# A change to a kernel

A Trainium2 kernel in raw Bass. Each change is traced through the code before it is run; then its result is given, and at the end why.

## The inputs

From the reference program:

~~~python
kernel_name = 'mk_sandwich_d1_jaxref_r4_25b501'
~~~

The reference program's inputs, by name, type and shape:

~~~text
L0_attn_hidden_states: float32 [16, 512, 256]
L0_attn_Wq: float32 [256, 256]
L0_attn_bq: float32 [256]
L0_attn_Wk: float32 [256, 256]
L0_attn_bk: float32 [256]
L0_attn_Wv: float32 [256, 256]
L0_attn_bv: float32 [256]
L0_ffn_ln_gamma: float32 [256]
L0_ffn_ln_beta: float32 [256]
L0_ffn_abel_w: float32 [256, 256]
L0_ffn_abel_b: float32 [256]
L0_ffn_moe_gate_w: float32 [256, 8]
L0_ffn_moe_gate_b: float32 [8]
L0_ffn_ew1: float32 [8, 256, 512]
L0_ffn_eb1: float32 [8, 512]
L0_ffn_ew2: float32 [8, 512, 256]
L0_ffn_eb2: float32 [8, 256]
L0_ffn_gens: float32 [3, 256, 256]
L0_ffn_gc_w: float32 [512, 1]
L0_ffn_gc_b: float32 [1]
~~~

## The kernel

This version passes the check below. Parts that the changes do not touch are left out, as marked.

~~~python
from contextlib import ExitStack
import concourse.bass as bass
from concourse import mybir
F32 = mybir.dt.float32
BF16 = mybir.dt.bfloat16
I32 = mybir.dt.int32
U32 = mybir.dt.uint32
ALU = mybir.AluOpType
ACT = mybir.ActivationFunctionType
AX_X = mybir.AxisListType.X
P = 128
EPS = 1e-5
HEADS, DH, BLK = 16, 16, 64
ORDER = [1, 2, 0, 7, 3, 4, 5, 6]
MEETS = [[(0, 320)], [(0, 512)], [(64, 448)], [(128, 256), (320, 512)]]
NT = len(MEETS)
CHUNKS = [
    [(1, 0, 0, 512)],
    [(0, 0, 0, 320), (2, 320, 64, 256)],
    [(2, 0, 256, 448), (3, 192, 128, 256), (3, 320, 320, 512)],
]
NCH = len(CHUNKS)
RUNS = [(0, 1, 2), (2, 0, 1), (3, 7, 1), (4, 3, 2), (6, 5, 2)]
Q_PART = [0, 0, 1, 1, 0, 2]
K_PART = [0, 1, 0, 1, 2, 0]
NGRP = len(Q_PART)
MASK_ROW = NGRP * DH
N_MASK = 4
N_MAX = 2
MAX_ROW = P - N_MAX
K_SCORE = MAX_ROW
K_EXP = MAX_ROW + N_MAX
BIG = 1e30
HOLES = [((1, 5), (3,)), ((2, 6), (4,)), ((3,), (1, 5)), ((4,), (2, 6))]
GROUP = 4
NG = HEADS // GROUP
UNITS = HEADS * NCH
QUADS = UNITS // GROUP
NPB = 8
B_FROM = 3
def tile(ap, t):
    return ap[:, t * P:(t + 1) * P]
def constants():
    import numpy as np
    q = np.zeros((K_EXP - MASK_ROW, 8 * BLK), np.float32)
    k = np.zeros((K_EXP - MASK_ROW, 8 * BLK), np.float32)
    for r, (left, right) in enumerate(HOLES):
        for pos, blk in enumerate(ORDER):
            cols = slice(pos * BLK, (pos + 1) * BLK)
            if blk in left:
                q[r, cols] = 1.0
            if blk in right:
                k[r, cols] = -BIG
    k[MAX_ROW - MASK_ROW:] = -1.0
    return q, k, np.eye(P, dtype=np.float32)
NE = 8
TOPK = 2
RT = 256
TB = 4
NROT = 3
HALVINGS = 8
SERIES = [6, 30, 120, 360, 720]
SERIES_FIRST = 1
V_QUADS = 2
ABEL_AT = {2: (0, 1), 3: (2, 3)}
ROT_AT = {4: 0, 5: 1, 6: 2}
TANH_AT = 4
RANK_AT = 5
NORM_CTX, NORM_X = 5, 6
DEST_AT = 6
STATS_AT = 8
SCATTER_AT = (0, 8, 9, 10)
TURN_XN = [8, 10]
PLUS_AT = 7
R_AT = (8, 9, 10)
W2_AT = range(8)
Z_BANK, RANK_BANK, R_BANK = (0, 1), 3, 3
def routed_sizes(tokens):
    region = tokens + RT
    tiles = (TOPK * tokens + NE * (RT - 1)) // RT
    return region, tiles + -tiles % 4
def ffn_constants(tokens):
    import numpy as np
    region, tiles = routed_sizes(tokens)
    before = np.triu(np.ones((P, P), np.float32), 1)
    wide = np.concatenate([np.arange(NE), np.arange(NE) * region, np.arange(tiles)]).astype(np.float32)
    p = np.arange(P)[:, None]
    batch, j = np.divmod(np.arange(tokens // P), TB)
    row = batch * TB * P + p * TB + j
    pad = tokens + np.arange(RT // P) * P + p
    return np.concatenate([np.eye(P, dtype=np.float32), before, np.broadcast_to(wide, (P, wide.size)),
                           row.astype(np.float32), pad.astype(np.float32)], 1)
def wait(eng, s, value):
    if not isinstance(value, int) or value > 0:
        eng.wait_ge(s, value)
def plain(eng):
    eng.nop(nofuse=True)
class Shape:
    def __init__(self, a):
        self.B, self.S, self.D = a["x"].shape
        self.NTOK = self.S // P
        self.KC = self.D // P
        self.TILES = self.B * self.NTOK
        self.TOKENS = self.TILES * P
        self.F = a["ew1"].shape[2]
        self.FC = self.F // P
        self.REGION, self.RTILES = routed_sizes(self.TOKENS)
        self.RB = RT // P
        self.ZW = self.D + NE + 1
        self.YW = self.D + 1
        self.AW = self.D + 1 + NE
        assert self.D == HEADS * DH and self.S == 8 * BLK and self.NTOK == TB
        assert self.RTILES == 4 * self.B + 8 and self.B == 2 * HALVINGS and self.FC == 4
class Kept:
    def __init__(self, nc, ctx, z):
        def sb(name, shape, dt=F32):
            return ctx.enter_context(nc.sbuf_tensor(name, shape, dt))
        def rows(name, shape):
            return nc.dram_tensor(name, shape, F32, kind="Internal").ap()
        self.z_rows = rows("z_rows", [NE * z.REGION + RT, z.ZW])
        self.y_rows = rows("y_rows", [z.TOKENS + RT, z.YW])
        self.abel_rows = rows("abel_rows", [z.TOKENS, z.D])
        self.base_rows = rows("base_rows", [z.TOKENS, z.D])
        self.x1_rows = rows("x1_rows", [z.TOKENS, z.D])
        self.eb2_spill = rows("eb2_spill", [NE, z.D])
        at = 2 * P + 2 * NE
        self.cst = sb("cst", [P, at + z.RTILES + z.TILES + z.RB])
        self.ident, self.numbers = self.cst[:, 0:P], self.cst[:, 2 * P:2 * P + NE]
        self.first_row, self.tile_no = self.cst[:, 2 * P + NE:at], self.cst[:, at:at + z.RTILES]
        self.token_row = self.cst[:, at + z.RTILES:at + z.RTILES + z.TILES]
        self.pad_row = self.cst[:, at + z.RTILES + z.TILES:]
        self.affine = sb("affine", [P, 2, z.KC])
        self.mv1 = sb("mv1", [P, z.TILES, 2])
        self.rstd1 = sb("rstd1", [P, z.TILES])
        self.abel_dot = sb("abel_dot", [P, z.TILES])
        self.neg_half = sb("neg_half", [P, z.NTOK])
        self.table = sb("table", [P, 2, z.RTILES], I32)
        self.tail = sb("tail", [P, NE], I32)
    def of_batches(self, rows, z):
        return rows[0:z.TOKENS, :].rearrange("(b p j) d -> b p j d", j=z.NTOK, p=P)
def front(nc, outer, a, z, kept, w1, w2, b1, b2):
    B, S, D, NTOK, KC, FC, RB = z.B, z.S, z.D, z.NTOK, z.KC, z.FC, z.RB
    ZW, YW, AW = z.ZW, z.YW, z.AW
    x = a["x"]
    ctx = ExitStack()
    with ctx:
        def sb(name, shape, dt=F32):
            return ctx.enter_context(nc.sbuf_tensor(name, shape, dt))
        def ps(name, shape, dt=F32):
            return ctx.enter_context(nc.psum_tensor(name, shape, dt))
        def sem(name):
            return outer.enter_context(nc.semaphore(name))
        wqkv = sb("wqkv", [P, KC, 3 * D])
        bqk_sb = sb("bqk_sb", [P, 4])
        bv_sb = sb("bv_sb", [P, 2, D])
        ident_sb = sb("ident_sb", [P, P])
        xin = [sb(f"xin{i}", [P, NTOK, D]) for i in range(2)]
        x1 = sb("x1", [P, NTOK, D])
        stat = sb("stat", [P, NTOK, 6])
        mv = sb("mv", [P, NTOK, 2])
        veps = sb("veps", [P, NTOK])
        rstd = sb("rstd", [P, NTOK])
        xn = sb("xn", [P, NTOK, D])
        xnT = sb("xnT", [P, KC, S])
        split = sb("split", [P, 4, 3, S], BF16)
        resid = sb("resid", [P, 2, S])
        rows_sb = resid
        def stack_of(mem):
            flat = mem[:, :, :, :].rearrange("p a b c -> p (a b c)").bitcast(BF16)
            two = flat.rearrange("p (t h s) -> p t h s", t=2, h=HEADS)
            return two[:, 0], two[:, 1]
        stacks = [stack_of(w2), stack_of(w1)]
        qst, kst = [q for q, _ in stacks], [k for _, k in stacks]
        vaug = [b2[:, :, :].rearrange("p e d -> p (e d)").rearrange("p (t h e) -> p t h e", t=NT, h=HEADS),
                sb("vaug1", [P, NT, HEADS, 32])[:, :, :, :]]
        mx = sb("mx", [P, NT * HEADS])
        mrow = sb("mrow", [NT * HEADS, N_MAX, P], BF16)
        pexp = sb("pexp", [P, NPB, S])
        ctxT = sb("ctxT", [P, NG, S])
        rden = sb("rden", [P, 2, HEADS])
        ctxn = sb("ctxn", [P, NTOK, D])
        cstat = sb("cstat", [P, NTOK, 6])
        cmv = sb("cmv", [P, NTOK, 2])
        cveps = sb("cveps", [P, NTOK])
        crstd = sb("crstd", [P, NTOK])
        shift = sb("x_shift", [P, NTOK])
        cshift = sb("ctx_shift", [P, NTOK])
        wab = sb("wab", [P, KC, AW])
        bias_ab = sb("bias_ab", [P, AW])
        before = sb("before", [P, P], BF16)
        ones = sb("ones", [P, P], BF16)
        zb = [sb(f"z{i}", [P, NTOK, ZW]) for i in range(2)]
        pre = [sb(f"pre{i}", [P, NTOK, AW]) for i in range(2)]
        zT = sb("zT", [P, KC, S])
        st1 = sb("st1", [P, NTOK, 6])
        mv0 = sb("mv0", [P, NTOK, 2])
# ... lines 197 to 223 left out
        tb = late[:, 6 * D:6 * D + 4 * z.RTILES].rearrange("p (n t) -> p n t", n=4)
# ... lines 225 to 227 left out
        scT = [ps(f"scT{i}", [P, S]) for i in range(2)]
        pv = ps("pv", [P, S])
        turn = ps("turn", [P, S])
        spill = nc.dram_tensor("split_spill", [2, 4, P, 3, S], BF16, kind="Internal").ap()
        s_const = sem("s_const")
        g_load = sem("g_load")
        r_load = sem("r_load")
        g_weights = sem("g_weights")
        s_rows = sem("s_rows")
        s_vpad = sem("s_vpad")
        g_init = sem("g_init")
        s_xin = [sem(f"s_xin{i}") for i in range(2)]
        s_xr = sem("s_xr")
        s_bn = sem("s_bn")
        s_stat = sem("s_stat")
        s_veps = sem("s_veps")
        s_rstd = sem("s_rstd")
        s_shift = sem("s_shift")
        s_xn = sem("s_xn")
        s_xt = sem("s_xt")
        s_xnT = sem("s_xnT")
        w_full = [sem(f"w_full{i}") for i in range(4)]
        w_free = [sem(f"w_free{i}") for i in range(4)]
        s_part1 = sem("s_part1")
        s_part2 = sem("s_part2")
        s_split = sem("s_split")
        s_spill = [sem(f"s_spill{i}") for i in range(4)]
        s_stack = [sem(f"s_stack{i}") for i in range(2)]
        s_m1 = sem("s_m1")
        s_mrow = sem("s_mrow")
        s_sc = sem("s_sc")
        s_exp = sem("s_exp")
        s_pv = sem("s_pv")
        s_ctxT = sem("s_ctxT")
        s_turn = sem("s_turn")
        s_rden = sem("s_rden")
        s_ctxn = sem("s_ctxn")
        s_cbn = sem("s_cbn")
        s_cstat = sem("s_cstat")
        s_cveps = sem("s_cveps")
        s_crstd = sem("s_crstd")
        s_cshift = sem("s_cshift")
        s_cln = sem("s_cln")
        s_x1 = sem("s_x1")
        s_x1st = sem("s_x1st")
        g_st = sem("g_st")
        g_mv = sem("g_mv")
        g_mv1 = sem("g_mv1")
        g_ve = sem("g_ve")
        g_rs = sem("g_rs")
        g_z = sem("g_z")
        g_best = sem("g_best")
        g_bi = sem("g_bi")
        g_lead = sem("g_lead")
        g_bf = sem("g_bf")
        g_hot = sem("g_hot")
        g_chosen = sem("g_chosen")
        g_bsum = sem("g_bsum")
        g_carry = sem("g_carry")
        g_tanh = sem("g_tanh")
        g_share = sem("g_share")
        g_weighed = sem("g_weighed")
        g_zw = sem("g_zw")
        g_zi = sem("g_zi")
        g_pick = sem("g_pick")
        g_df = sem("g_df")
        g_dest = sem("g_dest")
        g_scat = [sem(f"g_scat{i}") for i in range(2)]
        g_abel = sem("g_abel")
        g_abst = sem("g_abst")
        r_v = sem("r_v")
        r_plus = sem("r_plus")
        r_w2 = [sem(f"r_w2{i}") for i in range(2)]
        r_eb = sem("r_eb")
        g_tail = sem("g_tail")
        g_zero = sem("g_zero")
        g_table = sem("g_table")
        g_t = sem("g_t")
        N_CONST, N_LOAD, N_INIT = 6, 6, 7
        LOADS = len(RUNS) * 16
        SCATTERS = NTOK * TOPK * 16
        block = ctx.enter_context(nc.Block())
        def steps(eng, step):
            for s in range(6):
                step(s, s % 2, s // 2)
            with eng.Fori(3, B // 2 - 1) as i:
                step(2 * i, 0, i)
                step(2 * i + 1, 1, i)
            for s in range(B - 2, B + 3):
                step(s, s % 2, s // 2)
        def here(s, lag):
            return not isinstance(s, int) or 0 <= s - lag < B
        def fill(q, n):
            units = [(h, t) for h in range(HEADS) for t in range(NT)]
            some = units[max(q - B_FROM, 0) * len(units) // (QUADS - B_FROM):
                         max(q - B_FROM + 1, 0) * len(units) // (QUADS - B_FROM)]
            third = -(-len(some) // 3)
            return some[(n - 1) * third:n * third]
        def uses_of(s):
            banks = [[] for _ in range(4)]
            if s < 0:
                for n in range(SERIES_FIRST):
                    for i in range(NROT):
                        banks[i].append(("series", n))
                return banks
            if here(s, 0):
                for m in range(4):
                    banks[(2 + m) % 4].append("project")
            if here(s, 3):
                for k in range(KC):
                    banks[Z_BANK[k]].append("z")
            for q in range(QUADS):
                if here(s, 0):
                    if q < V_QUADS:
                        banks[2 + q].append("value")
                    for n in range(1, GROUP):
                        for h, t in fill(q, n):
                            banks[t].append(("max", h))
                if s == 0 and q == V_QUADS - 1:
                    for n in range(SERIES_FIRST, len(SERIES) + 1):
                        for i in range(NROT):
                            banks[i].append(("series", n))
                if here(s, 3):
                    for j in ABEL_AT.get(q, ()):
                        banks[j].append("abel")
                if 0 < s <= B and q in ROT_AT:
                    banks[ROT_AT[q]].append("rot")
                if here(s, 3) and q == RANK_AT:
                    banks[RANK_BANK].append("rank")
                if s == B and q in R_AT:
                    banks[R_BANK].append(("R", R_AT.index(q)))
                if s > B and q in W2_AT:
                    for half in range(FC // 2):
                        if q % 2 == s % 2:
                            banks[2 + half].append(("w2", q // 2, half))
            if here(s, 0):
                banks[0].append("turn")
            if s == B + 2:
                banks[2].append("eb2")
                banks[3].append("total")
            return banks
        USES = {s: uses_of(s) for s in range(-1, B + 3)}
        SAME = 4
        def upto(s, w, what):
            if isinstance(s, int):
                return sum(len(USES[r][w]) for r in range(-1, s)) + USES[s][w].index(what)
            return (s - SAME) * len(USES[SAME][w]) + upto(SAME, w, what)
        def full(eng, s, w, what):
            eng.wait_ge(w_full[w], upto(s, w, what) + 1)
        def freed(eng, s, w, what):
            eng.wait_ge(w_free[w], upto(s, w, what) + 1)
        def load_x(sp, dst, b, done):
            for pos, blk, n in RUNS:
                lo = pos % 2 * BLK
                sp.dma_start(dst[lo:lo + n * BLK, pos // 2, :], x[b, blk * BLK:(blk + n) * BLK, :]).then_inc(done, 16)
        def loads_of(b, par):
            return (b + 2 - par) // 2
        def s_is(s, n):
            return isinstance(s, int) and s == n
        def rot_of(s, par):
            if isinstance(s, int) and not 0 < s <= B:
                return None
            return "product" if par else "turned"
        @block.sync
        def _(sp):
            load_x(sp, xin[0], 0, s_xin[0])
            sp.dma_start(ident_sb[:, :], a["ident"]).then_inc(s_const, 16)
            sp.dma_start(wqkv[:, :, :], a["wqkvT"].rearrange("(k p) o -> p k o", p=P)).then_inc(s_const, 16)
            sp.dma_start(bqk_sb[:, :], a["bqk"]).then_inc(s_const, 16)
            sp.dma_start(bv_sb[:, :, :], a["bv_rep"]).then_inc(s_const, 16)
            sp.dma_start(rows_sb[MASK_ROW:K_EXP, 0, :], a["qrows"]).then_inc(s_const, 16)
            sp.dma_start(rows_sb[MASK_ROW:K_EXP, 1, :], a["krows"]).then_inc(s_const, 16)
# ... lines 400 to 436 left out
            def step(s, par, i):
# ... lines 438 to 493 left out
            steps(sp, step)
# ... lines 495 to 502 left out
            sp.dma_start(kept.z_rows[pad:pad + RT, :].rearrange("(r p) d -> p r d", p=P), zero).then_inc(g_tail, 16)
            sp.wait_ge(g_table, 1)
            for e in range(NE):
                row = sp.value_load(kept.tail[0:1, e:e + 1], min_val=e * z.REGION, max_val=e * z.REGION + z.TOKENS)
                sp.dma_start(kept.z_rows[bass.ds(row, RT), :].rearrange("(r p) d -> p r d", p=P), zero)\
# ... lines 508 to 513 left out
        def _(pe):
# ... lines 515 to 655 left out
            def experts_out(s, q):
# ... lines 657 to 661 left out
                for half in range(FC // 2):
# ... lines 663 to 670 left out
            def step(s, par, i):
# ... lines 672 to 730 left out
            steps(pe, step)
# ... lines 732 to 741 left out
        def _(act):
# ... lines 743 to 801 left out
            def step(s, par, i):
                proj, attend, finish, routes = here(s, 0), here(s, 1), here(s, 2), here(s, 3)
                if here(s, 4):
                    abel(s - 4, par)
                if proj:
                    first_part(s, 0)
                    for m in range(1, 4):
                        first_part(s, m)
                        second_part(s, m - 1)
                    second_part(s, 3)
                if routes:
                    for k in range(KC):
                        evac_z(s, s - 3, k)
                for q in range(QUADS):
                    for n in range(GROUP):
                        if attend:
                            exps(s - 1, q, n)
                        if q == NORM_CTX and finish:
                            norm_ctx(s - 2, n)
                        if q == NORM_X and (not isinstance(s, int) or s + 1 < B):
                            norm_x(s + 1, 1 - par, n)
                    if attend and q > 0 and q % NCH == 0:
                        evac_ctx(s - 1, q // NCH - 1)
                    if routes and q == TANH_AT:
                        tanh(s - 3)
                    if q in TURN_XN and (not isinstance(s, int) or s + 1 < B):
                        evac_xnT(s + 1, TURN_XN.index(q))
                    if s_is(s, 0) and q == V_QUADS - 1:
                        for r in range(NROT):
                            copy_rot(0, r, ("series", len(SERIES)), gET[:, r])
                    if q in ROT_AT and rot_of(s, par) == "turned":
                        copy_rot(s, ROT_AT[q], "rot", gET[:, ROT_AT[q]])
                    if s_is(s, B) and q in R_AT:
                        n = R_AT.index(q)
                        copy_rot(B, R_BANK, ("R", n), prod[:, n])
                    if isinstance(s, int) and s > B and q in W2_AT and q % 2 == s % 2:
                        n = q // 2
                        for half in range(FC // 2):
                            copy_rot(s, 2 + half, ("w2", n, half),
                                     w2[:, 4 * (s - B - 1) + n, 2 * half:2 * half + 2, :])
                if proj:
                    first_max(s)
                if attend:
                    evac_ctx(s - 1, NG - 1)
# ... lines 846 to 850 left out
            steps(act, step)
# ... lines 852 to 855 left out
        def _(dve):
# ... lines 857 to 889 left out
            nc.vector.tensor_scalar(gA[:, :, :, :], gA[:, :, :, :], 0.5 ** HALVINGS, None, ALU.mult).then_inc(r_v, 1)
            nc.vector.tensor_scalar(gAT[:, :, :, :], gAT[:, :, :, :], 0.5 ** HALVINGS, None, ALU.mult).then_inc(r_v, 1)
# ... lines 892 to 1018 left out
            def step(s, par, i):
# ... lines 1020 to 1082 left out
            steps(dve, step)
# ... lines 1084 to 1098 left out
            link(nc.vector.tensor_scalar(cnt[:, 4, :], count_f, float(RT - 1), None, ALU.add))
            link(nc.vector.tensor_copy(cnt_i[:, 0, :], cnt[:, 4, :]))
            link(nc.vector.tensor_scalar(cnt_i[:, 1, :], cnt_i[:, 0, :], RT.bit_length() - 1, None,
# ... lines 1102 to 1116 left out
            link(nc.vector.tensor_scalar(row, row, float(RT), None, ALU.mult))
# ... lines 1118 to 1126 left out
        def _(pool):
# ... lines 1128 to 1170 left out
            def step(s, par, i):
                if here(s, 0):
                    for m in range(4):
                        third_part(s, m)
                if not isinstance(s, int) or s + 1 < B:
                    ln1(s + 1)
                if here(s, 2):
                    b = s - 2
                    inverse(b, s_cstat, NTOK, cmv[:, :, 1], cveps, s_cveps, crstd, s_crstd)
                    residual(b)
                if isinstance(s, int) and s > B and here(s, 2):
                    normed(s - 2, par, i - 1)
                if here(s, 3):
                    scatter(s, s - 3, 1 - par)
                if here(s, 2) and (not isinstance(s, int) or s <= B):
                    normed(s - 2, par, i - 1)
            ln1(0)
            pool.wait_ge(g_init, N_INIT)
            steps(pool, step)
            for i in range(2):
                pool.wait_ge(g_scat[i], (B // 2) * SCATTERS)
def experts(nc, outer, a, z, kept, w1, w2, b1, b2, xs):
    B, D, NTOK, KC, F, FC, RB = z.B, z.D, z.NTOK, z.KC, z.F, z.FC, z.RB
    ZW, YW, RTILES = z.ZW, z.YW, z.RTILES
    largest = NE * z.REGION
    exp_ctx = ExitStack()
    with exp_ctx:
# ... lines 1198 to 1203 left out
        b1c = [sb(f"b1c{i}", [P, FC]) for i in range(2)]
        inT = [sb(f"inT{i}", [P, KC, RT]) for i in range(2)]
        hT = [sb(f"hT{i}", [P, FC, RT]) for i in range(2)]
# ... lines 1207 to 1219 left out
        in_ps = [ebank(f"in_ps{i}", KC * RT) for i in range(2)]
        h_ps = [ebank(f"h_ps{i}", FC * RT) for i in range(2)]
# ... lines 1222 to 1230 left out
        e_h = sem("e_h")
        e_hT = sem("e_hT")
# ... lines 1233 to 1247 left out
        def tiles(eng, step):
            for t in range(4):
                step(t, t, 0)
            with eng.Fori(1, B) as i:
                for n in range(4):
                    step(4 * i + n, n, i)
            for t in range(4 * B, RTILES):
                step(t, t % 4, t // 4)
        def there(t):
            return not isinstance(t, int) or t < RTILES
        def batch_here(i):
            return not isinstance(i, int) or i < B
        def lookup(eng, which, t, largest):
            return eng.value_load(kept.table[0:1, which, bass.ds(t, 1)], min_val=0, max_val=largest)
        @block.sync
        def _(sp):
            def load(t, n, i):
# ... lines 1265 to 1268 left out
                sp.dma_start(rows_in[n][:, :, :], kept.z_rows[bass.ds(row, RT), :].rearrange("(r p) d -> p r d", p=P))\
                  .then_inc(e_in[n], 16)
            def step(t, n, i):
                if n == 0 and (not isinstance(i, int) or i <= B):
                    wait(sp, e_base, i * NTOK)
                    if not isinstance(i, int) or i > 0:
                        sp.dma_start(kept.of_batches(kept.base_rows, z)[i - 1], base_out[:, :, :]).then_inc(e_bst, 16)
                    if batch_here(i):
                        wait(sp, e_bdot, i * NTOK)
                        sp.dma_start(abel_in[:, :, :], kept.of_batches(kept.abel_rows, z)[i]).then_inc(e_ab, 16)
                        sp.dma_start(xs[:, i, :, :], kept.of_batches(kept.x1_rows, z)[i]).then_inc(e_x1, 16)
                if there(t + AHEAD):
                    load(t + AHEAD, n, i + 1)
# ... lines 1282 to 1284 left out
            tiles(sp, step)
            sp.wait_ge(e_bst, 16 * B)
        @block.scalar
        def _(act):
            def gelu(t, par):
                act.wait_ge(e_b1, t + 1)
                wait(act, e_o, t - 1)
                for f in range(FC):
                    if f % 2 == 0:
                        act.wait_ge(e_h, t * (FC // 2) + f // 2 + 1)
                    nc.scalar.activation(hT[par][:, f, :], h_ps[par][:, f * RT:(f + 1) * RT], ACT.Gelu,
# ... lines 1296 to 1303 left out
            def step(t, n, i):
                if there(t + 1):
                    gelu(t + 1, 1 - n % 2)
                scale(t, n)
            gelu(0, 0)
            tiles(act, step)
        @block.gpsimd
        def _(pool):
# ... lines 1312 to 1323 left out
            def step(t, n, i):
                if there(t + 2):
                    rows_of(t + 2, (n + 2) % 4, i + n // 2)
                add(t, n)
            for t in range(2):
                rows_of(t, t, 0)
            tiles(pool, step)
            pool.wait_ge(e_added, RTILES * RB * 16)
        @block.tensor
        def _(pe):
            def turn_rows(t, n, i):
                pe.wait_ge(e_in[n], (i + 1) * 16)
                wait(pe, e_inT, (t - 1) * KC)
                for k in range(KC):
                    for r in range(RB):
                        ins = nc.tensor.transpose(in_ps[n % 2][:, k * RT + r * P:k * RT + (r + 1) * P],
                                                  rows_in[n][:, r, k * P:(k + 1) * P], kept.ident)
                ins.then_inc(e_turned, 1)
            def hidden(t, par):
                pe.wait_ge(e_w1, t + 1)
                pe.wait_ge(e_inT, (t + 1) * KC)
                wait(pe, e_hT, (t - 1) * FC)
                for f in range(FC):
                    for k in range(KC):
                        ins = nc.tensor.matmul(h_ps[par][:, f * RT:(f + 1) * RT], w1c[par][:, k, f * P:(f + 1) * P],
# ... lines 1349 to 1351 left out
            def result(t, par):
                e = lookup(pe, 0, t, NE - 1)
                wait(pe, e_out, t - 1)
                for r in range(RB):
                    for f in range(FC):
                        if r == 0:
                            pe.wait_ge(e_hT, t * FC + f + 1)
                        ins = nc.tensor.matmul(o_ps[par][:, r * D:(r + 1) * D], hT[par][:, f, r * P:(r + 1) * P],
                                               w2[:, bass.ds(e, 1), f, :].rearrange("p o d -> p (o d)"),
                                               start=(f == 0), stop=(f == FC - 1))
                ins.then_inc(e_o, 1)
            def step(t, n, i):
                if there(t + 1):
                    hidden(t + 1, 1 - n % 2)
                if there(t + 2):
                    turn_rows(t + 2, (n + 2) % 4, i + n // 2)
                result(t, n % 2)
# ... lines 1369 to 1371 left out
            tiles(pe, step)
        @block.vector
        def _(dve):
            def weights(t, n, i):
                e = lookup(dve, 0, t, NE - 1)
                par = n % 2
                wait(dve, e_h, (t - 1) * (FC // 2))
                nc.vector.tensor_copy(w1c[par][:, :, :], w1[:, bass.ds(e, 1), :, :].rearrange("p o k f -> p (o k) f"))\
                  .then_inc(e_w1, 1)
                wait(dve, e_hT, (t - 1) * FC)
# ... lines 1382 to 1387 left out
            def scale_rows(t, par):
                dve.wait_ge(e_turned, t + 1)
                for k in range(KC):
                    nc.vector.tensor_scalar(inT[par][:, k, :], in_ps[par][:, k * RT:(k + 1) * RT],
# ... lines 1392 to 1431 left out
            def step(t, n, i):
                if there(t + 2):
                    weights(t + 2, (n + 2) % 4, i + n // 2)
                    scale_rows(t + 2, n % 2)
                add_bias(t, n % 2)
                if batch_here(i):
                    base_part(i, n)
# ... lines 1439 to 1442 left out
            tiles(dve, step)
            dve.wait_ge(e_adot, B)
def last(nc, outer, a, z, kept, xs, out):
    B, D, NTOK, YW = z.B, z.D, z.NTOK, z.YW
# ... lines 1447 to 1580 left out
def sandwich_kernel(nc, a):
    z = Shape(a)
    with ExitStack() as outer:
# ... lines 1584 to 1587 left out
        w2 = weight("w2", [P, NE, z.FC, z.D])
        b1 = weight("b1", [P, NE, z.FC])
# ... lines 1590 to 1594 left out
def kernel(**inputs):
# ... lines 1596 to 1601 left out
    B, S, D = x.shape
# ... lines 1603 to 1632 left out
~~~

## The check

Each version is built for the chip and then run in the instruction-level simulator with its race detector on. The run must end, and the outputs must be finite and agree with the reference within bounds. A version can fail by a data race, a semaphore race, a deadlock, NaN or inf, wrong values, a read of memory that it has not written, or a refusal by the build. The simulator fills memory that was never written with NaN and refuses most reads of bytes that still belong to an earlier tile.

## Change 1, to the kernel above

~~~diff
--- before.py
+++ after.py
@@ -55,7 +55,7 @@
     return q, k, np.eye(P, dtype=np.float32)
 NE = 8
 TOPK = 2
-RT = 256
+RT = 128
 TB = 4
 NROT = 3
 HALVINGS = 8
@@ -110,7 +110,7 @@
         self.YW = self.D + 1
         self.AW = self.D + 1 + NE
         assert self.D == HEADS * DH and self.S == 8 * BLK and self.NTOK == TB
-        assert self.RTILES == 4 * self.B + 8 and self.B == 2 * HALVINGS and self.FC == 4
+        assert self.RTILES % 4 == 0 and self.RTILES >= 4 * self.B + 4 and self.B == 2 * HALVINGS and self.FC == 4
 class Kept:
     def __init__(self, nc, ctx, z):
         def sb(name, shape, dt=F32):
~~~

### Trace

1. The diff, in order.
 - `RT = 256` becomes `128`. It touches `routed_sizes`, `RB`, the constants, the DRAM rows `z_rows`/`y_rows`, `table`, `zero`, the shift by `RT.bit_length() - 1`, and `in_ps`, `h_ps`, `inT`, `hT`, `o_ps`.
 - The assert on `RTILES` becomes a multiple of 4 and at least `4 * B + 4`.

2. Sizes. The assert gives B = 16, D = 256, NTOK = 4, KC = 2, FC = 4, TOKENS = 8192.
 - Before: region 8448, tiles (16384 + 2040) // 256 = 71, rounded to 72, RB = 2.
 - After: region 8320, tiles (16384 + 1016) // 128 = 135, rounded to 136, RB = 1. The new assert holds: 136 % 4 = 0 and 136 >= 68.

3. Does `tiles` still visit every tile? The first trips are t = 0..3. `Fori(1, 16)` gives t = 4i + n, 4..63. The unrolled tail runs t = 64..135 with i = 16..33. `batch_here(i)` is false from 16, and the sync step's batch part stops after `i <= B`, so base, abel and x1 are not indexed past batch 15. `there(t + 2)` ends the lookahead at 136. This closes.

4. Routing arithmetic. `cnt` adds `RT - 1` = 127 and shifts by 128.bit_length() - 1 = 7, which is division by 128. `row * RT` stays an exact integer. The worst sum of ceilings is 135 tiles, within 136. Constants use the same `routed_sizes`. Tail zeroing at a row of at most e * 8320 + 8192 writes 128 rows and ends at the region's edge. These formulas agree.

5. Does `tb = late[:, 6 * D:6 * D + 4 * z.RTILES]` still fit? It ends at column 1536 + 544 = 2080, formerly 1824. The declaration of `late` is left out, so its width cannot be settled.

6. `in_ps` is `KC * RT` = 256 fp32, 1024 bytes, formerly a full 2048-byte bank. `ebank` is left out, so whether two such buffers share a bank is open. Within one buffer, `scale_rows` waits for `e_turned` at t + 1, raised after the last transpose, and the refill waits for `(t - 1) * KC` on `e_inT`. One buffer alone is ordered.

7. `h_ps` is `FC * RT`. Before, it was 1024 fp32 = 4096 bytes: f = 0, 1 in the first bank, f = 2, 3 in the second. Now it is 512 fp32 = 2048 bytes: columns 0, 128, 256, 384 for f = 0..3. Placed on a bank boundary, all four lie in one bank.

8. Is the gelu read still apart from the PE writes? The reader is:
 `if f % 2 == 0: act.wait_ge(e_h, t * (FC // 2) + f // 2 + 1)`
 - t = 0: f = 0 waits for 1, f = 2 waits for 2.
 - t = 10: 21 and 22.
 - t = 135: 271 and 272.
 `e_h` thus counts two halves per tile; DVE's `wait(dve, e_h, (t - 1) * (FC // 2))` uses the same count. The increment itself is in the lines left out after the matmul, but two per tile means the first comes once f = 0, 1 are done.

9. After that first increment PE goes on to f = 2 at columns 256..383. The waits printed in `hidden`, on `e_w1`, `e_inT` and `e_hT` at `(t - 1) * FC`, all stand before the f loop. None makes PE hold f = 2 until ACT has read f = 0 and 1. ACT reads columns 0..255 with `nc.scalar.activation(hT[par][:, f, :], h_ps[par]...)`.
 For t = 0, at `e_h` = 1, the ACT read of f = 0 and the PE write of f = 2 touch the same bank on the same 128 partitions. Bytes differ, but the Trainium skill's PSUM page states that a TensorE write and a ScalarE access to one bank and quadrant collide even on disjoint columns, and that guarding must be by bank. With RT = 256 the half count matched the bank border; now it does not.

10. Could another placement rescue it? If the 2048 bytes straddled two banks through packing, other buffers would share those banks with less ordering still. Accumulation itself is sound: the f groups follow each other, so a start flag clears no open group.

11. `result` at RB = 1 waits `e_hT` for each f at r = 0, and `o_ps` is read after `e_o`. `e_added` ends at 136 * 16 = 2176 against 2304 before. No hang appears in these.

12. Ranking. The unseen width of `late` could give a build refusal first, but nothing printed shows it. The half-tile `e_h` handshake within one bank recurs at every tile from t = 0. The forecast is a PSUM bank conflict between TensorE and ScalarE on `h_ps`.

Verdict before the run: it fails with a data race (chance of passing: 9 in 100).

### Result

The version failed with a data race.

~~~text
PsumBankConflict: PSUM bank conflict (core 0): Activation READ(h_ps0) and the earlier PE WRITE(h_ps0) both use PSUM bank 2, partitions 0-31, and nothing orders them: the earlier instruction is PE instruction #5697 and engine Activation is only synchronized with PE instructions through #5693.
Prior Instruction I-16559 :  PE Matmult out=[dt.float32@h_ps0_set+384:[[512, 128], [1, 128]]] in=[dt.float32@inT0_set+128:[[256, 128], [1, 128]], dt.float32@w1c0_set+896:[[1024, 128], [1, 128]]] start_tensor_calc=False stop_tensor_calc=True tile_size=(128, 128) tile_position=(0, 0)  update:S[e_h]++1
Current Instruction I-14703 : ACT Activation wait:S[e_h]>=1 out=[dt.float32@hT0_set:[[512, 128], [1, 128]]] in=[dt.float32@h_ps0_set:[[512, 128], [1, 128]], dt.float32@b1c0_set:[[4, 128], [1, 1]], 1, 0] func=ActivationFunctionType.Gelu  update:S[e_hT]++1
~~~

## Trying a fix

Step 9 found it: Activation reads `h_ps0` in bank 2 at `e_h` >= 1, ordered only through PE #5693, while PE #5697 writes `h_ps0` from column 384, f = 3. The first read must wait for the tile's second `e_h` increment, after which PE has left the bank.

~~~diff
--- before.py
+++ after.py
@@ -1291,6 +1291,6 @@
                 wait(act, e_o, t - 1)
                 for f in range(FC):
-                    if f % 2 == 0:
-                        act.wait_ge(e_h, t * (FC // 2) + f // 2 + 1)
+                    if f == 0:
+                        act.wait_ge(e_h, (t + 1) * (FC // 2))
                     nc.scalar.activation(hT[par][:, f, :], h_ps[par][:, f * RT:(f + 1) * RT], ACT.Gelu,
                                          bias=b1c[par][:, f:f + 1]).then_inc(e_hT, 1)
~~~

At t = 0 Activation now waits for 2, at t = 135 for 272, so all matmuls of the tile precede its first read. PE's refill already waits for `e_hT` at (t - 1) * FC, and `hidden` needs no read of its own tile, so no cycle arises. `h_ps0` in bank 2 suggests `in_ps` keeps two banks. Left-out lines of the expert phase or `last` may still hide an RT dependence. Chance of passing: 80 in 100.

The patched version passed the check.

The run confirms that waiting for both `e_h` increments of a tile orders the reads of `h_ps`, and that no second fault shows under the check; the patched version was not run on a chip. The patch cures the fault and keeps `RT = 128`. It gives up the overlap of the first two gelu slices with the matmuls of f = 2 and 3 in the same tile, which within one bank is the fault itself. That `in_ps` keeps two banks is a guess at the left-out `ebank`.

## Why change 1 failed

The rule is in the message, and the Trainium skill's PSUM page states it too: TensorE writes and ScalarE reads of one bank and quadrant collide even at disjoint columns, giving status 1004 and mostly wrong read data. At `RT = 256` each half of `h_ps` filled a whole bank, so the half count was also a bank count. A chip is harmed whenever the two overlap in time (not run).

The trace in hindsight. The forecast was right. Steps 7 to 9 decided it. Step 9 named the f = 2 write; the message names f = 3, ordered no better. Step 7's "Placed on a bank boundary" was an assumption, since `ebank` is left out; the message's bank 2 for both accesses supports it. Step 8 inferred the place of the `e_h` increment from the counts waited for, since its line is left out; the PE record with `S[e_h]++1` and the limit of what Activation is synchronized with confirm it. Step 10's "would share those banks" is a guess the result does not need. Step 5's doubt about `late` is settled as far as the check goes, for the patched version was built and passed with `RT = 128`. Step 6's doubt about how `in_ps` is placed stays open, but the patched version passed with its waits unchanged.

To carry over. When a tile size that sets a PSUM buffer's width is changed, recount which slices share a 2 KiB bank, and check that each TensorE write to a bank and quadrant is ordered, before or after, against every ScalarE or VectorE access to that bank and quadrant.
